# A change to a kernel

A Trainium2 kernel in raw Bass. Each change is traced through the code before it is run; then its result is given, and at the end why.

## The inputs

The reference program's inputs, by name, type and shape:

~~~text
dense_ctx: float32 [1024, 16]
ids: int32 [1024, 39]
tbl_0: float32 [12500, 16]
tbl_1: float32 [12500, 16]
tbl_2: float32 [125000, 16]
tbl_3: float32 [12500, 16]
tbl_4: float32 [1000, 16]
tbl_5: float32 [1250, 16]
tbl_6: float32 [1250, 16]
tbl_7: float32 [12500, 16]
tbl_8: float32 [1250, 16]
tbl_9: float32 [12500, 16]
tbl_10: float32 [125000, 16]
tbl_11: float32 [125000, 16]
tbl_12: float32 [12500, 16]
tbl_13: float32 [1000, 16]
tbl_14: float32 [125000, 16]
tbl_15: float32 [125000, 16]
tbl_16: float32 [125000, 16]
tbl_17: float32 [1000, 16]
tbl_18: float32 [125000, 16]
tbl_19: float32 [1250, 16]
tbl_20: float32 [1250, 16]
tbl_21: float32 [12500, 16]
tbl_22: float32 [1000, 16]
tbl_23: float32 [1000, 16]
tbl_24: float32 [1000, 16]
tbl_25: float32 [1000, 16]
tbl_26: float32 [12500, 16]
tbl_27: float32 [125000, 16]
tbl_28: float32 [1250, 16]
tbl_29: float32 [125000, 16]
tbl_30: float32 [1000, 16]
tbl_31: float32 [1250, 16]
tbl_32: float32 [1000, 16]
tbl_33: float32 [12500, 16]
tbl_34: float32 [12500, 16]
tbl_35: float32 [12500, 16]
tbl_36: float32 [1250, 16]
tbl_37: float32 [1250, 16]
tbl_38: float32 [125000, 16]
W_top1: float32 [400, 512]
b_top1: float32 [512]
W_top2: float32 [512, 256]
b_top2: float32 [256]
W_top3: float32 [256, 1]
L0_rec_f0: float32 [1521, 128]
L0_rec_f1: float32 [4992, 128]
L0_rec_f2: float32 [4992, 128]
~~~

## The kernel

This version passes the check below. Parts that the changes do not touch are left out, as marked.

~~~python
import concourse.bass as bass
from concourse import mybir
from contextlib import ExitStack
FP32 = mybir.dt.float32
F32R = mybir.dt.float32r
I32 = mybir.dt.int32
ALU = mybir.AluOpType
ACT = mybir.ActivationFunctionType
AX = mybir.AxisListType
B, F, D, H = 1024, 39, 16, 128
N1, N2, ND = 512, 256, 16
P = 128
BLK_B = P // D
TILE_B = 4 * BLK_B
QUADS = B // P
# ... lines 16 to 29 stand in the diff
D_OPS = sum(min(4, F - 4 * q) for q in D_PIECES)
PARTS = 4 * len(A_PIECES)
# ... lines 32 to 38 stand in the diff
S_SUM = [x + 7 for x in S_PAIR]
S_G = [2, 12, 22, 32]
S_G_FIRST = [2, 12, 22, 38]
L3_STEP = 3
S_L3 = range(25, 25 + F // L3_STEP)
S_L3_COPY = 38
S_H1 = range(41, 41 + N1 // P)
S_RELU1 = range(45, 47)
S_H2 = range(50, 50 + N2 // P)
S_RELU2 = 52
# ... lines 49 to 61 stand in the diff
            return ctx.enter_context(nc.sbuf_tensor(name, shape, dt))
        def bank(name):
            return ctx.enter_context(nc.psum_tensor(name, [P, 512], FP32))
# ... lines 65 to 87 stand in the diff
        pairs_hi = [sb(f"pairs_hi{i}", [KPART, COLS], F32R) for i in range(2)]
        pairs_lo = [sb(f"pairs_lo{i}", [KPART, COLS], F32R) for i in range(2)]
        cur1_hi = [sb(f"cur1_hi{i}", [P, COLS], F32R) for i in range(2)]
        cur1_lo = [sb(f"cur1_lo{i}", [P, COLS], F32R) for i in range(2)]
# ... lines 92 to 98 stand in the diff
        h2 = sb("h2", [P, N2 // P, P])
        sum2, sum3 = h2[:, 0, :], h2[:, 1, :]
        y = sum1[0:1, :]
        pieces = [bank(f"pieces{i}") for i in range(BANKS)]
        xbank = bank("xbank")
        cur1_bank = bank("cur1_bank")
        gbank = bank("gbank")
        h_sums = [xbank[:, m * P:(m + 1) * P] for m in range(N1 // P)]
        h1_last = [pieces[m][:, 0:P] for m in range(N1 // P)]
        h2_last = [pieces[4][:, m * P:(m + 1) * P] for m in range(N2 // P)]
        w0_raw = partners[1][:, 0:2, :].rearrange("p j c -> p (j c)")[:, 0:PAIRK * H].rearrange(
            "p (k m) -> p k m", m=H)
        w0_swapped = partners[1][:, 2:4, :].rearrange("p j c -> p (j c)")[:, 0:PAIRK * H].rearrange(
            "p (k m) -> p k m", m=H)
        w1_raw = [(parts[i][:, 0:n, :], slice(i * PARTS * H, (i * PARTS + n) * H))
                  for i, n in ((0, PARTS), (1, F - PARTS))]
        shift_rows = G[0:F].rearrange("p t f b -> p (t f b)")[:, 0:PAIRK * KPART].rearrange(
            "p (k r) -> p k r", r=KPART)
        x_wide = t["x_wide"]
        const_loaded = sem("const_loaded")
        w0_loaded = sem("w0_loaded")
# ... lines 120 to 125 stand in the diff
        w0_lo_ready = sem("w0_lo_ready")
# ... lines 127 to 137 stand in the diff
        pairs_ready = sem("pairs_ready")
        pairs_hi_ready = sem("pairs_hi_ready")
        pairs_lo_ready = sem("pairs_lo_ready")
        pairs_used = sem("pairs_used")
        cur1_hi_ready = sem("cur1_hi_ready")
        cur1_lo_ready = sem("cur1_lo_ready")
        sum1_ready = sem("sum1_ready")
        l2d_ready = sem("l2d_ready")
        l2a_ready = sem("l2a_ready")
        acc_done = sem("acc_done")
        prod_done = sem("prod_done")
# ... lines 149 to 155 stand in the diff
        l3_copied = sem("l3_copied")
        h1_ready = sem("h1_ready")
        h1_copied = sem("h1_copied")
        h2_ready = sem("h2_ready")
        h2_copied = sem("h2_copied")
        y_ready = sem("y_ready")
        y_copied = sem("y_copied")
        out_stored = sem("out_stored")
        block = ctx.enter_context(nc.Block())
        def wait(eng, s, value):
            if not isinstance(value, int) or value > 0:
                eng.wait_ge(s, value)
        def value(eng, v):
            if not isinstance(v, int):
                eng.compute_val(v)
            return v
        def over_quads(eng, quad):
            quad(0, True, False)
            with eng.Fori(1, QUADS - 1) as u:
                quad(u, False, False)
# ... lines 176 to 186 stand in the diff
                         t["w0"][0:whole, :].rearrange("(k p) m -> p k m", p=KPART)).then_inc(w0_loaded, 16)
            sp.dma_start(w0_raw[0:LAST_ROWS, PAIRK - 1, :], t["w0"][whole:, :]).then_inc(w0_loaded, 16)
            sp.dma_start(w0_swapped[F:KPART, 0, :], t["w0_swapped"][0:KPART - F, :]).then_inc(w0_loaded, 16)
            sp.dma_start(w0_swapped[:, 1:PAIRK - 1, :], t["w0_swapped"][KPART - F:whole - F, :].rearrange(
# ... lines 191 to 252 stand in the diff
                pool.wait_ge(acc_done, (g + 1) * D_OPS)
                pool.tensor_tensor(v[:, 0:8], v[:, 0:8], v[:, 8:16], ALU.add).then_inc(tree_done, 1)
                pool.wait_ge(tree_done, g * TREE + 1)
                pool.tensor_tensor(v[:, 0:4], v[:, 0:4], v[:, 4:8], ALU.add).then_inc(tree_done, 1)
# ... lines 257 to 324 stand in the diff
                    f = 4 * q + r
# ... lines 326 to 336 stand in the diff
                wait(act, pairs_used, g - 1)
                nc.scalar.activation(pairs_hi[buf][0:rows, :], pairs[buf][0:rows, :], ACT.Copy
                                     ).then_inc(pairs_hi_ready, 1)
            def copy_cur1_hi(tile, i):
                act.wait_ge(pairs_used, (tile + 1) * PAIRK)
                wait(act, l2d_ready, (tile - 1) * 4 * len(D_PIECES))
                nc.scalar.activation(cur1_hi[i % 2][:], cur1_bank[:], ACT.Copy).then_inc(cur1_hi_ready, 1)
            def copy_g(u, n):
                g = u * BLOCKS + n
                act.wait_ge(g_ready, g + 1)
# ... lines 347 to 353 stand in the diff
                wait(act, y_ready, u)
                nc.scalar.activation(sum2.rearrange("p (t b) -> p t b", b=TILE_B), G[:, :, F, :], ACT.Copy)
                nc.scalar.activation(sum3, xbank[:, 0:P], ACT.Copy).then_inc(l3_copied, 1)
            def relu1(u, half, sums=h_sums):
                act.wait_ge(h1_ready, u + 1)
                wait(act, h2_ready, u)
                for m in range(half * N1 // P // 2, (half + 1) * N1 // P // 2):
                    last = nc.scalar.activation(h1[:, m, :], sums[m], ACT.Relu,
                                                bias=bt1[:, m:m + 1])
                last.then_inc(h1_copied, 1)
            def relu2(u, sums=h_sums):
                act.wait_ge(h2_ready, u + 1)
                act.wait_ge(h1_ready, u + 1)
                for m in range(N2 // P):
                    last = nc.scalar.activation(h2[:, m, :], sums[m], ACT.Relu,
                                                bias=bt2[:, m:m + 1])
                last.then_inc(h2_copied, 1)
            def copy_y(u):
                act.wait_ge(y_ready, u + 1)
                nc.scalar.activation(sum1[0:1, bass.ds(u * P, P)], xbank[0:1, 0:P], ACT.Copy).then_inc(y_copied, 1)
            act.wait_ge(w1_loaded, 2 * 16)
            for part, cols in w1_raw:
                last = nc.scalar.activation(w1_hi[:, cols], part.rearrange("p f m -> p (f m)"), ACT.Copy)
            last.then_inc(w1_hi_ready, 1)
            act.wait_ge(w0_summed, 1)
# ... lines 379 to 394 stand in the diff
                    for s in range(4 * PIECES):
                        n, q = 4 * i + s // PIECES, s % PIECES
                        if q in A_PIECES:
# ... lines 398 to 405 stand in the diff
                            elif not first:
                                copy_g(u - 1, BLOCKS + n - G_LAG)
                        at = 4 * PIECES * i + s
                        if not first:
                            if at == S_L3_COPY:
                                copy_l3(u - 1)
                            if at in S_RELU1:
                                relu1(u - 1, S_RELU1.index(at))
                            if at == S_RELU2:
# ... lines 415 to 422 stand in the diff
            u = QUADS - 1
            for n in range(BLOCKS - G_LAG, BLOCKS):
                copy_g(u, n)
            copy_l3(u)
            relu1(u, 0, h1_last)
# ... lines 428 to 431 left out
        def _(dve):
            def sum_piece(u, n, q):
                g, i = u * BLOCKS + n, D_PIECES.index(q)
                if i == 0:
                    dve.wait_ge(prod_done, g * len(A_PIECES) + 1)
                dve.wait_ge(l2d_ready, g * len(D_PIECES) + i + 1)
                src = pieces[(n * PIECES + q) % BANKS]
                for r in range(min(4, F - 4 * q)):
                    f, e = 4 * q + r, 4 * i + r
                    acc = parts[n % 2][:, r, :]
                    if i > 0 and r % 2 == 0:
                        dve.wait_ge(acc_done, g * D_OPS + min(e - 2, D_OPS))
                    nc.vector.scalar_tensor_tensor(acc, src[:, r * H:(r + 1) * H], x_cols[n // 4][:, n % 4, f:f + 1],
                                                   acc, ALU.mult, ALU.add).then_inc(acc_done, 1)
# ... lines 446 to 459 stand in the diff
                                        ALU.mult).then_inc(pairs_ready, 1)
            def take_pairs_low(tile, i, k):
                g, buf, rows = tile * PAIRK + k, (i * PAIRK + k) % 2, rows_of(k)
                dve.wait_ge(pairs_hi_ready, g + 1)
                wait(dve, pairs_used, g - 1)
                nc.vector.tensor_tensor(pairs_lo[buf][0:rows, :], pairs[buf][0:rows, :],
                                        pairs_hi[buf][0:rows, :].bitcast(FP32), ALU.subtract
                                        ).then_inc(pairs_lo_ready, 1)
            def take_cur1(tile, col, i):
# ... lines 469 to 471 left out
                nc.vector.tensor_reduce(sum1[:, bass.ds(col, TILE_B)],
                                        cur1_bank[:].rearrange("p (b d) -> p b d", d=D), AX.X, ALU.add
                                        ).then_inc(sum1_ready, 1)
            def add_last_parts():
                g, v, out4 = QUADS * BLOCKS - 1, parts[(BLOCKS - 1) % 2], tails[(BLOCKS - 1) % 2]
                dve.wait_ge(prod_done, (g + 1) * len(A_PIECES))
                dve.wait_ge(acc_done, (g + 1) * D_OPS)
                nc.vector.tensor_tensor(v[:, 0:8], v[:, 0:8], v[:, 8:16], ALU.add).then_inc(tree_done, 1)
                dve.wait_ge(tree_done, g * TREE + 1)
                nc.vector.tensor_tensor(v[:, 0:4], v[:, 0:4], v[:, 4:8], ALU.add).then_inc(tree_done, 1)
                dve.wait_ge(cur2_ready, g - 1)
                dve.wait_ge(tree_done, g * TREE + 2)
                nc.vector.tensor_tensor(out4[:], v[:, 0:4], v[:, 16:20], ALU.add).then_inc(tree_done, 1)
            def halve_tails(u, n):
                g, v = u * BLOCKS + n, tails[n % 2]
                dve.wait_ge(tree_done, (g + 1) * TREE)
                nc.vector.tensor_tensor(v[:, 0:2], v[:, 0:2], v[:, 2:4], ALU.add).then_inc(halved, 1)
            def finish_cur2(u, n):
                g, v = u * BLOCKS + n, tails[n % 2]
                wait(dve, g_ready, g - 1)
                dve.wait_ge(halved, g + 1)
                nc.vector.tensor_tensor(cur2[n % 2][:], v[:, 0], v[:, 1], ALU.add).then_inc(cur2_ready, 1)
# ... lines 494 to 496 left out
            for rows, ks in ((KPART, slice(0, PAIRK - 1)), (LAST_ROWS, slice(PAIRK - 1, PAIRK))):
                last = nc.vector.tensor_tensor(w0_raw[0:rows, ks, :], w0_raw[0:rows, ks, :], w0_swapped[0:rows, ks, :],
                                               ALU.add)
            last.then_inc(w0_summed, 1)
            dve.wait_ge(w0_hi_ready, 1)
            for rows, ks in ((KPART, slice(0, PAIRK - 1)), (LAST_ROWS, slice(PAIRK - 1, PAIRK))):
                last = nc.vector.tensor_tensor(w0_lo[0:rows, ks, :], w0_raw[0:rows, ks, :],
                                               w0_hi[0:rows, ks, :].bitcast(FP32), ALU.subtract)
            last.then_inc(w0_lo_ready, 1)
            dve.wait_ge(w1_hi_ready, 1)
            for part, cols in w1_raw:
                last = nc.vector.tensor_tensor(w1_lo[:, cols], part.rearrange("p f m -> p (f m)"),
                                               w1_hi[:, cols].bitcast(FP32), ALU.subtract)
            last.then_inc(w1_lo_ready, 1)
            make_first_pairs(0)
            for k in range(1, PAIRK):
                make_first_pairs(k)
                take_pairs_low(0, 0, k - 1)
            take_pairs_low(0, 0, PAIRK - 1)
            take_cur1(0, 0, 0)
            def quad(u, first, last):
                for i in range(TILES):
                    tile, more = u * TILES + i, not (last and i == TILES - 1)
                    for s in range(4 * PIECES):
# ... lines 521 to 523 left out
                        if q in (Q_HALVE, Q_FINISH):
# ... lines 525 to 527 left out
                            elif not first:
                                step(u - 1, BLOCKS + n - 2)
                        if more and s in S_PAIR:
                            make_pairs(tile + 1, i + 1, S_PAIR.index(s))
                        if more and s in S_LOW:
                            take_pairs_low(tile + 1, i + 1, S_LOW.index(s))
                        if more and s == S_SUM[-1] + 2:
                            take_cur1(tile + 1, (tile + 1) * TILE_B, i + 1)
            over_quads(dve, quad)
            halve_tails(QUADS - 1, BLOCKS - 2)
            finish_cur2(QUADS - 1, BLOCKS - 2)
            add_last_parts()
            halve_tails(QUADS - 1, BLOCKS - 1)
# ... lines 541 to 557 stand in the diff
            def sum_pairs(tile, i, k):
                g, buf, rows = tile * PAIRK + k, (i * PAIRK + k) % 2, rows_of(k)
                pe.wait_ge(pairs_lo_ready, g + 1)
                if k == 0:
                    wait(pe, cur1_lo_ready, tile)
                    wait(pe, sum1_ready, tile)
                hi, lo = pairs_hi[buf][0:rows, :], pairs_lo[buf][0:rows, :]
                nc.tensor.matmul(cur1_bank[:], w0_hi[0:rows, k, :], hi, start=k == 0, stop=False)
                nc.tensor.matmul(cur1_bank[:], w0_lo[0:rows, k, :], hi, start=False, stop=False)
                nc.tensor.matmul(cur1_bank[:], w0_hi[0:rows, k, :], lo, start=False, stop=k == PAIRK - 1
                                 ).then_inc(pairs_used, 1)
            def layer2_piece(u, n, q):
                width = min(4, F - 4 * q) * H
                dst = pieces[(n * PIECES + q) % BANKS]
                g, back = (u * BLOCKS + n, q - BANKS) if q >= BANKS else (u * BLOCKS + n - 1, q - BANKS + PIECES)
                if back in D_PIECES:
                    wait(pe, acc_done, g * D_OPS + min(4 * (D_PIECES.index(back) + 1), D_OPS))
                else:
                    wait(pe, prod_done, g * len(A_PIECES) + A_PIECES.index(back) + 1)
                lo, hi = cur1_lo[n // 4 % 2], cur1_hi[n // 4 % 2]
                cols = slice(n % 4 * P, (n % 4 + 1) * P)
                ws = slice(4 * q * H, 4 * q * H + width)
                nc.tensor.matmul(dst[:, 0:width], hi[:, cols], w1_hi[:, ws], start=True, stop=False)
                nc.tensor.matmul(dst[:, 0:width], hi[:, cols], w1_lo[:, ws], start=False, stop=False)
                nc.tensor.matmul(dst[:, 0:width], lo[:, cols], w1_hi[:, ws], start=False, stop=True
                                 ).then_inc(l2d_ready if q in D_PIECES else l2a_ready, 1)
# ... lines 584 to 597 stand in the diff
                    last.then_inc(l3_ready, 1)
            def top1_early(u, m, sums):
                dst, ms = sums[m], slice(m * P, (m + 1) * P)
# ... lines 601 to 607 stand in the diff
                last = nc.tensor.matmul(dst, wt1[:, 2, ms], sum3, start=False, stop=True)
                if m == N1 // P - 1:
                    last.then_inc(h1_ready, 1)
            def top2(u, m, sums=h_sums):
                pe.wait_ge(h1_copied, (u + 1) * 2)
                for k in range(N1 // P):
                    last = nc.tensor.matmul(sums[m], wt2[:, k, m * P:(m + 1) * P], h1[:, k, :],
                                            start=k == 0, stop=k == N1 // P - 1)
                if m == N2 // P - 1:
                    last.then_inc(h2_ready, 1)
            def top3(u):
                pe.wait_ge(h2_copied, u + 1)
                for k in range(N2 // P):
                    last = nc.tensor.matmul(xbank[0:1, 0:P], wt3[:, k:k + 1], h2[:, k, :], start=k == 0,
                                            stop=k == N2 // P - 1)
                last.then_inc(y_ready, 1)
            def warm_up(count, bank):
# ... lines 625 to 642 stand in the diff
                    shift_first(k + ahead)
# ... lines 644 to 661 stand in the diff
                            if n >= G_LAG:
                                make_g(u, n - G_LAG)
                            elif not first:
                                make_g(u - 1, BLOCKS + n - G_LAG)
# ... lines 666 to 672 stand in the diff
                                top1_early(u - 1, S_H1.index(at), h_sums)
                                top1_late(u - 1, S_H1.index(at), h_sums)
                            if at in S_H2:
                                top2(u - 1, S_H2.index(at))
                            if at == S_Y:
                                top3(u - 1)
            over_quads(pe, quad)
            u = QUADS - 1
            pe.wait_ge(cur1_lo_ready, QUADS * TILES)
            pe.wait_ge(sum1_ready, QUADS * TILES)
            warm_up(4, cur1_bank)
            make_g(u, BLOCKS - 3)
            warm_up(4, cur1_bank)
            make_g(u, BLOCKS - 2)
            pe.wait_ge(acc_done, QUADS * BLOCKS * D_OPS)
            pe.wait_ge(prod_done, QUADS * BLOCKS * len(A_PIECES))
            for m in range(N1 // P):
                top1_early(u, m, h1_last)
            warm_up(5, cur1_bank)
            make_g(u, BLOCKS - 1)
            for step in range(F // L3_STEP):
                layer3(u, step, QUADS * TILES)
            pe.wait_ge(l3_copied, u + 1)
            for m in range(N1 // P):
# ... lines 697 to 700 left out
def kernel(**inputs):
    import numpy as np
    import concourse.bacc as bacc
    from concourse.bass_utils import run_bass_kernel_spmd
    i = np.arange(F)
# ... lines 706 to 735 stand in the diff
~~~

## The check

Each version is built for the chip and then run in the instruction-level simulator with its race detector on. The run must end, and the outputs must be finite and agree with the reference within bounds. A version can fail by a data race, a semaphore race, a deadlock, NaN or inf, wrong values, a read of memory that it has not written, or a refusal by the build. The simulator fills memory that was never written with NaN and refuses most reads of bytes that still belong to an earlier tile. The race detector takes semaphore waits and drains, with what follows from them, as order. Queue order serves between TensorE's matmuls and transposes, except in the row-tile case below; on another engine it does not order a compute instruction's write after an earlier compute instruction's read, whatever the distance. It also counts as data races, when nothing orders them, two engines on one PSUM bank and 32-partition quadrant, reads included; two matmuls from different row tiles of one tiling mode into one bank and quadrant; and two Pool instructions in which different Q7 cores both read or both write the same 16 partitions, the cores being counted from each operand's start partition. A wait on an engine's compute instruction covers its earlier compute instructions. Most reads of SBUF or PSUM bytes last written under another tensor's name are refused, padding included.

## Change 1, to the kernel above

~~~diff
--- before.py
+++ after.py
@@ -16,14 +16,14 @@
 TILES, BLOCKS = 4, 16
 COLS = 4 * P
 REP = 3
-ONE = REP * F
-ROW = ONE + 1
 FX = F + 1
 KPART = REP * F
 SHIFTS = F // 2 + 1
 PAIRK = (SHIFTS + REP - 1) // REP
 LAST_ROWS = (SHIFTS - REP * (PAIRK - 1)) * F
 XT_ROWS = 2 * F
+X_STEP = XT_ROWS
+X_LOADS, WIDE_STORES, DIAG_LOADS = 1, 3, BLK_B
 PIECES = 10
 A_PIECES = [0, 2, 4, 6, 8]
 D_PIECES = [1, 3, 5, 7, 9]
@@ -32,7 +32,6 @@
 WARM_UP = 14
 TREE = 3
 BANKS = 5
-S_T = [14, 20, 30, 20]
 S_PAIR = [3 + 4 * k for k in range(PAIRK)]
 S_HIGH = [x + 1 for x in S_PAIR]
 S_LOW = [x + 2 for x in S_PAIR]
@@ -49,13 +48,13 @@
 S_Y = 55
 G_LAG = 3
 Q_HALVE, Q_FINISH = 7, 8
-GATHER_BLOCKS = 14
-EARLY = 7
-AHEAD = 27
-S_ROWS = [7, 11, 15]
+FIELDS = 4
+GATHERS = (F + FIELDS - 1) // FIELDS
+WIDE = F + 20
+S_X = [14, 20, 30, 20]
 def rows_of(k):
     return KPART if k < PAIRK - 1 else LAST_ROWS
-def cin_kernel(nc, t, tables, out):
+def cin_kernel(nc, t, out):
     ctx = ExitStack()
     with ctx:
         def sb(name, shape, dt=FP32):
@@ -65,23 +64,22 @@
         def sem(name):
             return ctx.enter_context(nc.semaphore(name))
         ident = sb("ident", [P, P])
-        blockmask = sb("blockmask", [P, BLK_B])
         w0_hi = sb("w0_hi", [KPART, PAIRK, H], F32R)
         w0_lo = sb("w0_lo", [KPART, PAIRK, H], F32R)
         w1_hi = sb("w1_hi", [P, F * H], F32R)
         w1_lo = sb("w1_lo", [P, F * H], F32R)
         w2 = sb("w2", [P, F, H])
-        wt1 = sb("wt1", [P, 3, N1])
-        wt1_dense = sb("wt1_dense", [ND, N1])
+        wt1 = sb("wt1", [P, 4, N1])
         wt2 = sb("wt2", [P, N1 // P, N2])
         wt3 = sb("wt3", [P, N2 // P])
         bt1 = sb("bt1", [P, N1 // P])
         bt2 = sb("bt2", [P, N2 // P])
-        dense = sb("dense", [ND, B])
-        ids = sb("ids", [P, QUADS, F], I32)
-        emb = sb("emb", [P, F, D])
-        emb_rows = sb("emb_rows", [P, D, ROW])
-        x_cols = [sb(f"x_cols{i}", [P, 4, ROW]) for i in range(TILES)]
+        dense = sb("dense", [P, B])
+        ids = sb("ids", [P, B // TILE_B, GATHERS], I32)
+        first_row = sb("first_row", [P, GATHERS], I32)
+        rows = [sb(f"rows{i}", [P, GATHERS], I32) for i in range(2)]
+        emb = [sb(f"emb{i}", [P, GATHERS, D]) for i in range(2)]
+        x_cols = [sb(f"x_cols{i}", [P, 4, FX]) for i in range(TILES)]
         x_rep = [sb(f"x_rep{i}", [KPART, COLS]) for i in range(2)]
         partners = [sb(f"partners{i}", [KPART, PAIRK, COLS]) for i in range(2)]
         pairs = [sb(f"pairs{i}", [KPART, COLS]) for i in range(2)]
@@ -92,7 +90,7 @@
         parts = [sb(f"parts{i}", [P, PARTS, H]) for i in range(2)]
         tails = [sb(f"tails{i}", [P, 4, H]) for i in range(2)]
         cur2 = [sb(f"cur2_{i}", [P, H]) for i in range(2)]
-        x_diag = [sb(f"x_diag{i}", [P, FX, BLK_B]) for i in range(2)]
+        x_diag = [sb(f"x_diag{i}", [P, 4, BLK_B, FX]) for i in range(2)]
         G = sb("G", [P, TILES, FX, TILE_B])
         sum1 = sb("sum1", [P, B])
         h1 = sb("h1", [P, N1 // P, P])
@@ -120,6 +118,7 @@
         w1_loaded = sem("w1_loaded")
         top_loaded = sem("top_loaded")
         ids_loaded = sem("ids_loaded")
+        first_row_loaded = sem("first_row_loaded")
         zeros_set = sem("zeros_set")
         w0_summed = sem("w0_summed")
         w0_hi_ready = sem("w0_hi_ready")
@@ -127,11 +126,11 @@
         w1_hi_ready = sem("w1_hi_ready")
         w1_lo_ready = sem("w1_lo_ready")
         gathered = sem("gathered")
-        rows_copied = sem("rows_copied")
+        rows_ready = sem("rows_ready")
         ones_set = sem("ones_set")
-        x_loaded = [sem(f"x_loaded{i}") for i in range(TILES)]
+        x_rep_loaded = [sem(f"x_rep_loaded{i}") for i in range(2)]
         transposed = sem("transposed")
-        x_rep_ready = sem("x_rep_ready")
+        x_cols_ready = sem("x_cols_ready")
         first_partners = sem("first_partners")
         wide_stored = sem("wide_stored")
         partners_loaded = [sem(f"partners_loaded{i}") for i in range(2)]
@@ -149,7 +148,8 @@
         tree_done = sem("tree_done")
         halved = sem("halved")
         cur2_ready = sem("cur2_ready")
-        x_diag_ready = sem("x_diag_ready")
+        diag_cleared = sem("diag_cleared")
+        x_diag_loaded = [sem(f"x_diag_loaded{i}") for i in range(2)]
         g_ready = sem("g_ready")
         g_copied = sem("g_copied")
         l3_ready = sem("l3_ready")
@@ -176,11 +176,11 @@
             quad(QUADS - 1, False, True)
         @block.sync
         def _(sp):
-            sp.dma_start(ids[:], t["ids"].rearrange("(u p) f -> p u f", p=P)).then_inc(ids_loaded, 16)
+            sp.dma_start(ids[:], t["ids"]).then_inc(ids_loaded, 16)
+            sp.dma_start(first_row[:], t["first_row"]).then_inc(first_row_loaded, 16)
             for part, cols in w1_raw:
                 sp.dma_start(part, t["w1"][cols, :].rearrange("(f g) m -> g f m", g=H)).then_inc(w1_loaded, 16)
             sp.dma_start(ident[:], t["ident"]).then_inc(const_loaded, 16)
-            sp.dma_start(blockmask[:], t["blockmask"]).then_inc(const_loaded, 16)
             sp.dma_start(shift_rows, t["shift_rows"]).then_inc(const_loaded, 16)
             whole = KPART * (PAIRK - 1)
             sp.dma_start(w0_raw[:, 0:PAIRK - 1, :],
@@ -191,62 +191,80 @@
                 "(k p) m -> p k m", p=KPART)).then_inc(w0_loaded, 16)
             sp.dma_start(w0_swapped[0:LAST_ROWS, PAIRK - 1, :], t["w0_swapped"][whole - F:, :]
                          ).then_inc(w0_loaded, 16)
-            sp.dma_start(w2[:], t["w2"].rearrange("(f g) m -> g f m", g=H)).then_inc(top_loaded, 16)
-            sp.dma_start(wt1[:], t["wt1"][0:3 * P, :].rearrange("(k p) n -> p k n", p=P)).then_inc(top_loaded, 16)
-            sp.dma_start(wt1_dense[:], t["wt1"][3 * P:3 * P + ND, :]).then_inc(top_loaded, 16)
-            sp.dma_start(wt2[:], t["wt2"].rearrange("(k p) n -> p k n", p=P)).then_inc(top_loaded, 16)
-            sp.dma_start(wt3[:], t["wt3"]).then_inc(top_loaded, 16)
-            sp.dma_start(bt1[:], t["bt1"]).then_inc(top_loaded, 16)
-            sp.dma_start(bt2[:], t["bt2"]).then_inc(top_loaded, 16)
-            sp.dma_start(dense[:], t["dense"]).then_inc(top_loaded, 16)
-            def load_tile(u, i):
-                copied = value(sp, u + 1)
-                diag_used = value(sp, (u - 1) * BLOCKS + 4 * (i + 1))
-                weighed = value(sp, ((u - 1) * BLOCKS + 4 * (i + 1)) * len(A_PIECES))
-                wait(sp, x_diag_ready, diag_used)
-                wait(sp, prod_done, weighed)
-                wait(sp, rows_copied, copied)
-                for j in range(4):
-                    first = i * TILE_B + j * BLK_B
-                    sp.dma_start(x_cols[i][:, j, :], emb_rows[first:first + BLK_B]).then_inc(x_loaded[i], 16)
-            def spread_tile(tile, i):
-                copied, stored = value(sp, tile + 1), value(sp, tile * 16)
-                used = value(sp, (tile - 1) * PAIRK)
-                sp.wait_ge(x_rep_ready, copied)
-                sp.dma_start(x_wide[bass.ds(tile, 1), :, :].rearrange("o r c -> (o r) c"), x_rep[i % 2][0:XT_ROWS, :]
-                             ).then_inc(wide_stored, 16)
+            def store_tile(tile, i):
+                gathers = value(sp, (tile + 1) * GATHERS * 16)
+                flat = x_wide[bass.ds(tile, 1), :, :]
+                src = emb[i % 2]
+                sp.wait_ge(gathered, gathers)
+                whole = bass.AP(flat.tensor, flat.offset, [[D, P], [FIELDS * COLS, GATHERS], [1, D]])
+                sp.dma_start(whole, src[:]).then_inc(wide_stored, 16)
+                some = bass.AP(flat.tensor, flat.offset + (F + 1) * COLS, [[D, (FIELDS - 1) * TILE_B], [1, D]])
+                sp.dma_start(some, src[TILE_B:P, 0, :]).then_inc(wide_stored, 16)
+                more = bass.AP(flat.tensor, flat.offset + (F + FIELDS) * COLS, [[D, P], [FIELDS * COLS, 4], [1, D]])
+                sp.dma_start(more, src[:, 1:5, :]).then_inc(wide_stored, 16)
+            def load_x(tile, i):
+                stored = value(sp, (tile + 1) * WIDE_STORES * 16)
+                used, turned = value(sp, (tile - 1) * PAIRK), value(sp, tile - 1)
                 wait(sp, pairs_ready, used)
+                wait(sp, x_cols_ready, turned)
                 sp.wait_ge(wide_stored, stored)
+                first = x_wide[bass.ds(tile, 1), 0:F, :].rearrange("o r c -> (o r) c")
+                for r in range(REP):
+                    sp.dma_start(x_rep[i % 2][r * F:(r + 1) * F, :], first).then_inc(x_rep_loaded[i % 2], 16)
+            def load_partners(tile, i):
                 for r in range(REP):
                     steps = len(range(r, SHIFTS, REP))
                     first = x_wide[bass.ds(tile, 1), r:r + F, :].rearrange("o r c -> (o r) c")
                     src = bass.AP(first.tensor, first.offset, [[COLS, F], [REP * COLS, steps], [1, COLS]])
                     sp.dma_start(partners[i % 2][r * F:(r + 1) * F, 0:steps, :], src
                                  ).then_inc(partners_loaded[i % 2], 16)
-            load_tile(0, 0)
-            load_tile(0, 1)
+            def load_diag(tile, i):
+                turned, used = value(sp, tile + 1), value(sp, (tile - 1) * 4)
+                sp.wait_ge(x_cols_ready, turned)
+                wait(sp, g_ready, used)
+                for b in range(BLK_B):
+                    at = slice(b * D, (b + 1) * D)
+                    sp.dma_start(x_diag[i % 2][at, :, b, :], x_cols[i][at]).then_inc(x_diag_loaded[i % 2], 16)
+            store_tile(0, 0)
+            load_x(0, 0)
+            sp.dma_start(w2[:], t["w2"].rearrange("(f g) m -> g f m", g=H)).then_inc(top_loaded, 16)
+            sp.dma_start(wt1[:], t["wt1"].rearrange("(k p) n -> p k n", p=P)).then_inc(top_loaded, 16)
+            sp.dma_start(wt2[:], t["wt2"].rearrange("(k p) n -> p k n", p=P)).then_inc(top_loaded, 16)
+            sp.dma_start(wt3[:], t["wt3"]).then_inc(top_loaded, 16)
+            sp.dma_start(bt1[:], t["bt1"]).then_inc(top_loaded, 16)
+            sp.dma_start(bt2[:], t["bt2"]).then_inc(top_loaded, 16)
+            sp.dma_start(dense[:], t["dense"]).then_inc(top_loaded, 16)
+            store_tile(1, 1)
+            load_x(1, 1)
             sp.wait_ge(w0_lo_ready, 1)
-            spread_tile(1, 1)
+            load_partners(1, 1)
+            sp.wait_ge(diag_cleared, 2)
+            load_diag(0, 0)
             def quad(u, first, last):
-                load_tile(u, 2)
-                spread_tile(u * TILES + 2, 2)
-                load_tile(u, 3)
-                spread_tile(u * TILES + 3, 3)
-                if not last:
-                    load_tile(u + 1, 0)
-                    load_tile(u + 1, 1)
-                    spread_tile((u + 1) * TILES, 0)
-                    spread_tile((u + 1) * TILES + 1, 1)
+                for i in range(TILES):
+                    tile, ahead = u * TILES + i, not (last and i >= TILES - 2)
+                    if ahead:
+                        store_tile(tile + 2, (i + 2) % TILES)
+                        load_x(tile + 2, (i + 2) % TILES)
+                        load_partners(tile + 2, (i + 2) % TILES)
+                    if not (last and i == TILES - 1):
+                        load_diag(tile + 1, (i + 1) % TILES)
             over_quads(sp, quad)
             sp.wait_ge(y_copied, QUADS)
             sp.dma_start(out, y).then_inc(out_stored, 16)
             sp.wait_ge(out_stored, 16)
         @block.gpsimd
         def _(pool):
-            def gather(u, f):
+            def find_rows(tile, i):
+                wait(pool, gathered, value(pool, (tile - 1) * GATHERS * 16))
+                wait(pool, wide_stored, value(pool, (tile - 1) * WIDE_STORES * 16))
+                pool.tensor_tensor(rows[i % 2][:], ids[:, bass.ds(tile, 1), :].rearrange("p o j -> p (o j)"),
+                                   first_row[:], ALU.add).then_inc(rows_ready, 1)
+                pool.wait_ge(rows_ready, value(pool, tile + 1))
+            def gather(tile, i, j):
                 pool.indirect_dma_start(
-                    emb[:, f, :], None, tables[f],
-                    bass.IndirectOffsetOnAxis(ap=next_ids[:, f:f + 1], axis=0)).then_inc(gathered, 16)
+                    emb[i % 2][:, j, :], None, t["table"],
+                    bass.IndirectOffsetOnAxis(ap=rows[i % 2][:, j:j + 1], axis=0)).then_inc(gathered, 16)
             def add_parts(u, n):
                 g, v, out4 = u * BLOCKS + n, parts[n % 2], tails[n % 2]
                 pool.wait_ge(prod_done, (g + 1) * len(A_PIECES))
@@ -257,68 +275,41 @@
                 wait(pool, cur2_ready, g - 1)
                 pool.wait_ge(tree_done, g * TREE + 2)
                 pool.tensor_tensor(out4[:], v[:, 0:4], v[:, 16:20], ALU.add).then_inc(tree_done, 1)
-            def make_x_diag(u, n):
-                g = u * BLOCKS + n
-                wait(pool, g_ready, g - 1)
-                x = x_cols[n // 4][:, n % 4, ONE - F:ONE + 1]
-                pool.tensor_tensor(x_diag[n % 2][:], x.unsqueeze(2).to_broadcast([P, FX, BLK_B]),
-                                   blockmask[:].unsqueeze(1).to_broadcast([P, FX, BLK_B]), ALU.mult
-                                   ).then_inc(x_diag_ready, 1)
-            next_ids = sb("next_ids", [P, F], I32)
-            ids_moved = sem("ids_moved")
-            def move_ids(u):
-                pool.tensor_copy(next_ids[:], ids[:, u, :]).then_inc(ids_moved, 1)
-                pool.wait_ge(ids_moved, u + 1)
-            pool.memset(emb_rows[:, :, ONE:ONE + 1], 1.0).then_inc(ones_set, 1)
             pool.wait_ge(ids_loaded, 16)
-            move_ids(0)
-            for f in range(F):
-                gather(0, f)
-            pool.wait_ge(gathered, F * 16)
-            pool.wait_ge(rows_copied, 1)
-            move_ids(1)
-            for f in range(AHEAD):
-                gather(1, f)
+            pool.wait_ge(first_row_loaded, 16)
+            for tile in range(2):
+                find_rows(tile, tile)
+                for j in range(GATHERS):
+                    gather(tile, tile, j)
+                if tile == 0:
+                    for i in range(2):
+                        pool.memset(x_diag[i][:], 0.0).then_inc(diag_cleared, 1)
+                    for i in range(TILES):
+                        pool.memset(x_cols[i][:, :, F:FX], 1.0).then_inc(ones_set, 1)
+            find_rows(2, 2)
+            for j in range(GATHERS):
+                gather(2, 2, j)
+            find_rows(3, 3)
             def quad(u, first, last):
-                for n in range(0 if first else -EARLY, BLOCKS - EARLY):
-                    k = n + EARLY
-                    if first:
-                        shares = range(min(F, AHEAD + 2 * n), min(F, AHEAD + 2 * n + 2))
-                    elif k > 0 and not last:
-                        shares = range(min(F, F * (k - 1) // GATHER_BLOCKS), min(F, F * k // GATHER_BLOCKS))
-                    else:
-                        shares = ()
-                    for f in shares:
-                        gather(u + 1, f)
-                    add_parts(u, n)
-                    if k == 0 and not last:
-                        pool.wait_ge(gathered, (u + 1) * F * 16)
-                        pool.wait_ge(rows_copied, u + 1)
-                        move_ids(u + 1)
-                    make_x_diag(u, n)
-            pool.wait_ge(const_loaded, 3 * 16)
+                for n in range(BLOCKS):
+                    i, k = n // 4, n % 4
+                    tile = u * TILES + i + 3
+                    if not (last and i >= 1):
+                        for j in range(GATHERS * k // 4, GATHERS * (k + 1) // 4):
+                            gather(tile, i + 3, j)
+                    if k == 3 and not last:
+                        find_rows(tile + 1, i + 4)
+                    if not (last and n == BLOCKS - 1):
+                        add_parts(u, n)
             over_quads(pool, quad)
-            for n in range(BLOCKS - EARLY, BLOCKS - 1):
-                add_parts(QUADS - 1, n)
-                make_x_diag(QUADS - 1, n)
-            make_x_diag(QUADS - 1, BLOCKS - 1)
         @block.scalar
         def _(act):
-            def copy_rows(u, r):
-                if r == 0:
-                    act.wait_ge(gathered, (u + 1) * F * 16)
-                    for i in range(TILES):
-                        wait(act, x_loaded[i], u * 4 * 16)
-                last = nc.scalar.activation(emb_rows[:, :, r * F:(r + 1) * F], emb[:].rearrange("p f d -> p d f"),
-                                            ACT.Copy)
-                if r == REP - 1:
-                    last.then_inc(rows_copied, 1)
             def weigh_piece(u, n, q):
                 g, i = u * BLOCKS + n, A_PIECES.index(q)
                 k = g * len(A_PIECES) + i
                 if i == 0:
                     wait(act, tree_done, (g - 1) * TREE)
-                    act.wait_ge(x_loaded[n // 4], (u + 1) * 4 * 16)
+                    act.wait_ge(x_cols_ready, u * TILES + n // 4 + 1)
                 act.wait_ge(l2a_ready, k + 1)
                 src = pieces[(n * PIECES + q) % BANKS]
                 for r in range(4):
@@ -326,11 +317,15 @@
                     last = nc.scalar.activation(parts[n % 2][:, 4 * i + r, :], src[:, r * H:(r + 1) * H], ACT.Copy,
                                                 scale=x_cols[n // 4][:, n % 4, f:f + 1])
                 last.then_inc(prod_done, 1)
-            def copy_x_rep(tile, i):
+            def copy_x_cols(tile, i):
                 act.wait_ge(transposed, tile + 1)
-                wait(act, pairs_ready, (tile - 1) * PAIRK)
-                wait(act, wide_stored, (tile - 2) * 16)
-                nc.scalar.activation(x_rep[i % 2][:], xbank[0:KPART, :], ACT.Copy).then_inc(x_rep_ready, 1)
+                wait(act, acc_done, (tile - 3) * 4 * D_OPS)
+                if i >= 2:
+                    wait(act, x_diag_loaded[i % 2], (tile - i) // 2 * 16 * DIAG_LOADS)
+                else:
+                    wait(act, x_diag_loaded[i % 2], (tile - i - 2) // 2 * 16 * DIAG_LOADS)
+                src = xbank[:, 0:4 * X_STEP].rearrange("p (j f) -> p j f", f=X_STEP)
+                nc.scalar.activation(x_cols[i][:, :, 0:F], src[:, :, 0:F], ACT.Copy).then_inc(x_cols_ready, 1)
             def take_pairs_high(tile, i, k):
                 g, buf, rows = tile * PAIRK + k, (i * PAIRK + k) % 2, rows_of(k)
                 act.wait_ge(pairs_ready, g + 1)
@@ -347,7 +342,7 @@
                 if n == 0:
                     wait(act, l3_copied, u)
                 dst = G[:, n // 4, :, (n % 4) * BLK_B:(n % 4 + 1) * BLK_B]
-                nc.scalar.activation(dst, gbank[:, 0:FX * BLK_B].rearrange("p (f b) -> p f b", b=BLK_B),
+                nc.scalar.activation(dst, gbank[:, 0:FX * BLK_B].rearrange("p (b f) -> p f b", f=FX),
                                      ACT.Copy).then_inc(g_copied, 1)
             def copy_l3(u):
                 act.wait_ge(l3_ready, u + 1)
@@ -379,16 +374,13 @@
             nc.scalar.activation(w0_hi[:, 0:PAIRK - 1, :], w0_raw[:, 0:PAIRK - 1, :], ACT.Copy)
             nc.scalar.activation(w0_hi[0:LAST_ROWS, PAIRK - 1, :], w0_raw[0:LAST_ROWS, PAIRK - 1, :], ACT.Copy
                                  ).then_inc(w0_hi_ready, 1)
-            act.wait_ge(ones_set, 1)
-            for r in range(REP):
-                copy_rows(0, r)
-            copy_x_rep(0, 0)
-            copy_x_rep(1, 1)
+            act.wait_ge(ones_set, TILES)
+            copy_x_cols(0, 0)
             for k in range(PAIRK):
                 take_pairs_high(0, 0, k)
             copy_cur1_hi(0, 0)
             act.wait_ge(w1_lo_ready, 1)
-            act.wait_ge(top_loaded, 8 * 16)
+            act.wait_ge(top_loaded, 7 * 16)
             def quad(u, first, last):
                 for i in range(TILES):
                     tile, more = u * TILES + i, not (last and i == TILES - 1)
@@ -398,8 +390,8 @@
                             weigh_piece(u, n, q)
                         if more and s in S_HIGH:
                             take_pairs_high(tile + 1, i + 1, S_HIGH.index(s))
-                        if s == S_T[i] + 1 and not (last and i >= TILES - 2):
-                            copy_x_rep(tile + 2, i + 2)
+                        if more and s == S_X[i] + 1:
+                            copy_x_cols(tile + 1, (i + 1) % TILES)
                         if s - 1 in (S_G_FIRST if i == 0 else S_G):
                             if n >= G_LAG:
                                 copy_g(u, n - G_LAG)
@@ -415,8 +407,6 @@
                                 relu2(u - 1)
                             if at - 1 == S_Y:
                                 copy_y(u - 1)
-                        if i == 2 and s in S_ROWS and not last:
-                            copy_rows(u + 1, S_ROWS.index(s))
                         if more and s == S_SUM[-1] + 1:
                             copy_cur1_hi(tile + 1, i + 1)
             over_quads(act, quad)
@@ -446,14 +436,14 @@
             def make_pairs(tile, i, k):
                 g, buf, rows = tile * PAIRK + k, (i * PAIRK + k) % 2, rows_of(k)
                 if k == 0:
-                    dve.wait_ge(x_rep_ready, tile + 1)
+                    dve.wait_ge(x_rep_loaded[i % 2], (tile - i % 2) * 8 * REP + 16 * REP)
                     dve.wait_ge(partners_loaded[i % 2], (tile - i % 2) * 8 * REP + i % 2 * 16 * REP)
                 wait(dve, pairs_lo_ready, g - 1)
                 nc.vector.tensor_tensor(pairs[buf][0:rows, :], partners[i % 2][0:rows, k, :], x_rep[i % 2][0:rows, :],
                                         ALU.mult).then_inc(pairs_ready, 1)
             def make_first_pairs(k):
                 rows = rows_of(k)
-                dve.wait_ge(x_rep_ready, 1)
+                dve.wait_ge(x_rep_loaded[0], 16 * REP)
                 dve.wait_ge(first_partners, k + 1)
                 wait(dve, pairs_lo_ready, k - 1)
                 nc.vector.tensor_tensor(pairs[k % 2][0:rows, :], pieces[k % BANKS][0:rows, :], x_rep[0][0:rows, :],
@@ -541,17 +531,18 @@
             finish_cur2(QUADS - 1, BLOCKS - 1)
         @block.tensor
         def _(pe):
-            def transpose_x(tile, u, i, first=True):
-                pe.wait_ge(x_loaded[i], (u + 1) * 4 * 16)
-                wait(pe, x_rep_ready, tile)
-                if i == 3 and not first:
-                    pe.wait_ge(y_copied, u)
+            def transpose_x(tile, i, first=True):
+                pe.wait_ge(x_rep_loaded[i % 2], (tile - i % 2) * 8 * REP + 16 * REP)
+                wait(pe, x_cols_ready, tile)
+                if i == 2 and not first:
+                    pe.wait_ge(y_copied, (tile - i) // TILES)
                 for j in range(4):
-                    last = nc.tensor.transpose(xbank[0:KPART, j * P:(j + 1) * P], x_cols[i][:, j, 0:KPART], ident[:])
+                    last = nc.tensor.transpose(xbank[:, j * X_STEP:(j + 1) * X_STEP],
+                                               x_rep[i % 2][0:XT_ROWS, j * P:(j + 1) * P], ident[0:XT_ROWS, 0:XT_ROWS])
                 last.then_inc(transposed, 1)
             def shift_first(k):
                 if k == 0:
-                    pe.wait_ge(x_rep_ready, 1)
+                    pe.wait_ge(x_rep_loaded[0], 16 * REP)
                 wait(pe, pairs_ready, k - BANKS + 1)
                 nc.tensor.matmul(pieces[k % BANKS][0:rows_of(k), :], shift_rows[:, k, 0:rows_of(k)], x_rep[0][0:F, :],
                                  start=True, stop=True).then_inc(first_partners, 1)
@@ -584,14 +575,16 @@
             def make_g(u, n):
                 g = u * BLOCKS + n
                 pe.wait_ge(cur2_ready, g + 1)
-                pe.wait_ge(x_diag_ready, g + 1)
+                if n % 4 == 0:
+                    tile = u * TILES + n // 4
+                    pe.wait_ge(x_diag_loaded[n // 4 % 2], (tile - n // 4 % 2) * 8 * DIAG_LOADS + 16 * DIAG_LOADS)
                 wait(pe, g_copied, g)
-                nc.tensor.matmul(gbank[:, 0:FX * BLK_B], cur2[n % 2][:], x_diag[n % 2][:].rearrange("p f b -> p (f b)"),
+                nc.tensor.matmul(gbank[:, 0:FX * BLK_B], cur2[n % 2][:], x_diag[n // 4 % 2][:, n % 4].rearrange("p b f -> p (b f)"),
                                  start=True, stop=True).then_inc(g_ready, 1)
             def layer3(u, step, tiles):
                 if step == 0:
                     pe.wait_ge(g_copied, (u + 1) * BLOCKS)
-                    pe.wait_ge(x_rep_ready, tiles)
+                    pe.wait_ge(x_cols_ready, tiles)
                 for f in range(step * L3_STEP, (step + 1) * L3_STEP):
                     last = nc.tensor.matmul(xbank[:, 0:P], w2[:, f, :], G[:, :, f, :], start=f == 0, stop=f == F - 1)
                 if step == F // L3_STEP - 1:
@@ -601,7 +594,7 @@
                 if m == 0:
                     pe.wait_ge(sum1_ready, (u + 1) * TILES)
                 nc.tensor.matmul(dst, wt1[:, 0, ms], sum1[:, bass.ds(u * P, P)], start=True, stop=False)
-                nc.tensor.matmul(dst, wt1_dense[:, ms], dense[:, bass.ds(u * P, P)], start=False, stop=False)
+                nc.tensor.matmul(dst, wt1[:, 3, ms], dense[:, bass.ds(u * P, P)], start=False, stop=False)
             def top1_late(u, m, sums):
                 dst, ms = sums[m], slice(m * P, (m + 1) * P)
                 nc.tensor.matmul(dst, wt1[:, 1, ms], sum2, start=False, stop=False)
@@ -625,18 +618,16 @@
                 for _ in range(count):
                     nc.tensor.matmul(bank[:], w1_hi[:, 0:P], w1_hi[:, 0:512], start=True, stop=True)
             pe.wait_ge(w1_hi_ready, 1)
-            pe.wait_ge(gathered, F * 16)
+            pe.wait_ge(gathered, GATHERS * 16)
             warm_up(WARM_UP, pieces[0])
-            pe.wait_ge(const_loaded, 3 * 16)
-            transpose_x(0, 0, 0)
-            warm_up(4, pieces[0])
-            pe.wait_ge(w0_hi_ready, 1)
-            pe.wait_ge(w0_lo_ready, 1)
+            pe.wait_ge(const_loaded, 2 * 16)
             ahead = BANKS
             for k in range(ahead):
                 shift_first(k)
                 if k == 1:
-                    transpose_x(1, 0, 1)
+                    transpose_x(0, 0)
+            pe.wait_ge(w0_hi_ready, 1)
+            pe.wait_ge(w0_lo_ready, 1)
             for k in range(PAIRK):
                 sum_pairs(0, 0, k)
                 if k + ahead < PAIRK:
@@ -644,18 +635,17 @@
             warm_up(6, pieces[4])
             pe.wait_ge(w1_hi_ready, 1)
             pe.wait_ge(w1_lo_ready, 1)
-            pe.wait_ge(top_loaded, 8 * 16)
+            pe.wait_ge(top_loaded, 7 * 16)
             def quad(u, first, last):
                 for i in range(TILES):
                     tile, more = u * TILES + i, not (last and i == TILES - 1)
-                    nu, ni = (u, i + 2) if i < TILES - 2 else (u + 1, i + 2 - TILES)
                     pe.wait_ge(cur1_hi_ready, tile + 1)
                     pe.wait_ge(cur1_lo_ready, tile + 1)
                     for s in range(4 * PIECES):
                         n, q = 4 * i + s // PIECES, s % PIECES
                         layer2_piece(u, n, q)
-                        if s == S_T[i] and not (last and i >= TILES - 2):
-                            transpose_x(tile + 2, nu, ni, first)
+                        if more and s == S_X[i]:
+                            transpose_x(tile + 1, (i + 1) % TILES, first)
                         if more and s in S_SUM:
                             sum_pairs(tile + 1, i + 1, S_SUM.index(s))
                         if s in (S_G_FIRST if i == 0 else S_G):
@@ -666,7 +656,7 @@
                         at = 4 * PIECES * i + s
                         if not first:
                             if at in S_L3:
-                                layer3(u - 1, S_L3.index(at), u * TILES + 3)
+                                layer3(u - 1, S_L3.index(at), u * TILES + 2)
                             if at in S_H1:
                                 if at == S_H1[0]:
                                     pe.wait_ge(l3_copied, u)
@@ -706,30 +696,37 @@
     w0 = np.asarray(inputs["L0_rec_f0"])
     rows = np.concatenate([i * F + (i + s) % F for s in range(SHIFTS)])
     swapped = np.concatenate([(i + s) % F * F + i for s in range(1, SHIFTS)])
-    blockmask = np.repeat(np.eye(BLK_B, dtype=np.float32), D, axis=0)
+    field = np.minimum(np.arange(GATHERS * FIELDS), F) % F
+    tables = [np.asarray(inputs[f"tbl_{f}"]) for f in range(F)]
+    begins = np.concatenate([[0], np.cumsum([len(v) for v in tables])[:-1]]).astype(np.int32)
+    by_field = np.asarray(inputs["ids"]).reshape(B // TILE_B, TILE_B, F)[:, :, field]
+    ids = by_field.reshape(B // TILE_B, TILE_B, GATHERS, FIELDS).transpose(3, 1, 0, 2).reshape(P, B // TILE_B, GATHERS)
+    first_row = np.repeat(begins[field].reshape(GATHERS, FIELDS).T, TILE_B, axis=0)
+    wt1 = np.zeros((4 * P, N1), np.float32)
+    wt1[0:3 * P + ND] = np.asarray(inputs["W_top1"])
+    dense = np.zeros((P, B), np.float32)
+    dense[0:ND] = np.asarray(inputs["dense_ctx"]).T
     k, row = np.arange(PAIRK)[:, None], np.arange(KPART)[None, :]
     source = (row % F + REP * k + row // F) % F
     shift_rows = (np.arange(F)[:, None, None] == source).astype(np.float32)
     def by_partition(v):
         return np.ascontiguousarray(np.asarray(v).reshape(-1, P).T)
     arrays = {
-        "ids": np.asarray(inputs["ids"]),
+        "ids": np.ascontiguousarray(ids), "first_row": np.ascontiguousarray(first_row),
         "w0": w0[rows], "w0_swapped": w0[swapped],
         "w1": np.asarray(inputs["L0_rec_f1"]), "w2": np.asarray(inputs["L0_rec_f2"]),
-        "wt1": np.asarray(inputs["W_top1"]), "bt1": by_partition(inputs["b_top1"]),
+        "wt1": wt1, "bt1": by_partition(inputs["b_top1"]),
         "wt2": np.asarray(inputs["W_top2"]), "bt2": by_partition(inputs["b_top2"]),
         "wt3": by_partition(inputs["W_top3"]),
-        "dense": np.ascontiguousarray(np.asarray(inputs["dense_ctx"]).T),
-        "ident": np.eye(P, dtype=np.float32), "blockmask": blockmask,
-        "shift_rows": shift_rows,
+        "dense": dense,
+        "ident": np.eye(P, dtype=np.float32),
+        "shift_rows": shift_rows, "table": np.concatenate(tables, axis=0),
     }
-    for f in range(F):
-        arrays[f"tbl_{f}"] = np.asarray(inputs[f"tbl_{f}"])
     nc = bacc.Bacc("TRN2", target_bir_lowering=False, num_devices=1)
     t = {k: nc.dram_tensor(f"in_{k}", v.shape, mybir.dt.from_np(v.dtype), kind="ExternalInput").ap()
          for k, v in arrays.items()}
-    t["x_wide"] = nc.dram_tensor("x_wide", (B // TILE_B, XT_ROWS, COLS), FP32, kind="Internal").ap()
+    t["x_wide"] = nc.dram_tensor("x_wide", (B // TILE_B, WIDE, COLS), FP32, kind="Internal").ap()
     out = nc.dram_tensor("out", (1, B), FP32, kind="ExternalOutput").ap()
-    cin_kernel(nc, t, [t[f"tbl_{f}"] for f in range(F)], out)
+    cin_kernel(nc, t, out)
     r = run_bass_kernel_spmd(nc, [{f"in_{k}": v for k, v in arrays.items()}], core_ids=[0])
     return r.results[0]["out"].reshape(B, 1)
~~~

### Trace

1. The diff, hunk by hunk.
 - Constants: `ONE`, `ROW`, `S_T`, `AHEAD` and others go. `FIELDS=4`, `GATHERS=10`, `WIDE=59`, `X_STEP=78`, `WIDE_STORES=3`, `DIAG_LOADS=8` and `S_X` come.
 - SBUF: `emb_rows`, `blockmask` and `wt1_dense` go. `wt1` has 4 slabs and `dense` 128 rows. `first_row`, `rows[2]` and `emb[2]` come. `x_cols` shrinks and `x_diag` holds a tile.
 - Semaphores: `rows_copied`, `x_loaded`, `x_rep_ready` and `x_diag_ready` go. `rows_ready`, `x_rep_loaded[2]`, `x_cols_ready`, `diag_cleared` and `x_diag_loaded[2]` come. `gathered` stays single.
 - SP: `store_tile`, `load_x`, `load_partners`, `load_diag`.
 - Pool: `find_rows`, per-tile gathers, memsets.
 - ACT: `copy_x_cols` replaces `copy_rows` and `copy_x_rep`; `copy_g` is reordered.
 - DVE: waits renamed to `x_rep_loaded`.
 - PE: `transpose_x` reads `x_rep` and writes `xbank`; `make_g` waits per tile.
 - Host: one joined table, permuted ids, padded arrays.

2. Space and layout. `x_diag` grows from 2*40*8*4 = 2560 to 2*4*8*40*4 = 10240 bytes. `x_cols` falls from 4*4*118*4 = 7552 to 2560, and `emb_rows` frees 16*118*4 = 7552. `wt1` with `wt1_dense` keeps its 4 slabs of 2048 bytes. The printed SBUF changes shrink the total, so no space question arises.

3. Are all `x_wide` rows written before they are read? Partition p = 32*field + b has offset 16*p, so four fields make four rows of 512. `whole` writes rows 0 to 39, row 39 being field 0 through `np.minimum(..., F) % F`. `some` starts at row 40 with partitions 32 to 127, fields 1 to 3. `more` starts at row 43 with groups 1 to 4, fields 4 to 19, ending at row 58. The largest shift, 19, reads rows 19 to 57. `sp.wait_ge(wide_stored, stored)` with (tile+1)*48 closes this.

4. Can `wide_stored` be met early? Stores of tile 1 are issued only after `load_x(0, 0)` has waited for 48, and this repeats per tile. The Pool wait of (tile-1)*48 therefore sees no mixing of increments.

5. `x_rep` reuse. Tile 2 overwrites `x_rep[0]` after `pairs_ready` 7 and `x_cols_ready` 1. The first closes the DVE reads and, through `first_partners`, the `shift_first` reads; the second closes the transpose. `load_partners` follows the same waits. `partners[1]`, which held raw w0, is filled after `w0_lo_ready`. `x_rep_loaded[0]` is 48 for tile 0 and 2*24+48 = 96 for tile 2, agreeing with `make_pairs`.

6. `x_cols` and `xbank`. Four outputs of 78 columns take 312 of 512 columns, one bank, 78 input rows and 128 output partitions, with a 78 by 78 identity. Transposes fall at positions 14, 60, 110 and 140 of a quad. The one at 60 waits for `y_copied`, after `S_Y` 55. Layer 3 waits for `u * TILES + 2`, the count after the copy at 15. That closes the bank sharing.

7. Is `x_cols[i]` still being read when `copy_x_cols` writes it? Tile 4 waits for `acc_done` through tile 0 and for `x_diag_loaded[0]` at (4-0-2)//2*128 = 128. Tile 6 with i=2 waits for 256, the loads of tiles 0 and 2. `load_diag(2)` cannot start before `g_ready` 4, and `make_g` had waited for 128. ACT's own earlier scale reads are covered by the later `tree_done` waits, since Pool waited for `prod_done` first. The ones column is set under `ones_set` 4. This closes.

8. `x_diag`. Both buffers are cleared before `diag_cleared` 2, and DMAs fill only the diagonal partitions. `make_g` waits once per tile: 128 for tile 0 and 2*64+128 = 256 for tile 2. Its operand is ordered (b f), and `copy_g` reads `gbank` as (b f), so values agree.

9. `find_rows` and its buffers. The add is int32 on Pool into SBUF, legal for that engine, and `rows_ready` tile+1 precedes the gathers. Before rewriting `rows[0]`, tile 2 asks for `gathered` at 1*160. Does 160 mean that tile 0 is complete?

10. The first trips on Pool: `find_rows(0, 0)`, ten `gather(0, 0, j)`, the memsets, then `find_rows(1, 1)`. Its waits have values (1-1)*160 = 0 and (1-1)*48 = 0, and `wait` skips zero. Only `rows_ready` 2 is waited for, which concerns the add. Then ten `gather(1, 1, j)` go out. No instruction on Pool has waited for tile 0's gathers.

11. Twenty DMAs, each `.then_inc(gathered, 16)`, can thus be in flight on one semaphore, able to reach 320. Three waits ask for 160 meanwhile: SP in `store_tile(0, 0)`, PE in `pe.wait_ge(gathered, GATHERS * 16)`, and Pool in `find_rows(2, 2)`. Nine complete gathers of tile 0 plus parts of tile 1's gathers can make 160.

12. Does the shared Pool queue make them finish in order? The Trainium skill's DMA page says that completion is not ordered across the 16 engines, that each engine posts its own +1, and that two in-flight DMAs sharing one semaphore can meet a wait before the earlier one has landed. It asks for one semaphore per in-flight slot. The memsets between the two batches take time but are no wait. The suspicion holds.

13. Before the change, `pool.wait_ge(gathered, F * 16)` stood before the second quad's gathers, and `pool.wait_ge(gathered, (u + 1) * F * 16)` before each later batch. Each of these Pool waits then covered all increments issued so far. The new order removes that.

14. A middle trip repeats it: in `quad(u)`, Pool issues tile 4u+i+3 after `find_rows` waited only for tile 4u+i+1. SP's `store_tile` of 4u+i+2 waits for a count that both tiles can feed. In the last quad gathers stop at tile 31 and the last wait is for 32*160, which is exact.

15. Deadlock: late in tile i of a quad, Pool asks for the store of tile 4u+i+2. SP issues it after `load_diag` of tile 4u+i, which needs only `g_ready` through tile 4u+i-2. `top_loaded` has seven loads and `const_loaded` two, matching the waits. No cycle appears.

16. Ranking: the `gathered` fault exists from the first SP wait on and in every later tile, and does not depend on values. Its consequence, SP reading `emb[0]` before a gather has landed, is a data hazard that follows from the same wait. The forecast is a semaphore race on `gathered`. The doubt is whether the detector credits gathers of one queue with completing in order.

Verdict before the run: it fails with a semaphore race (chance of passing: 24 in 100).

### Result

The version failed with a semaphore race.

~~~text
SemaphoreRace: Pool (I-537) increments semaphore 112:gathered from 160 to 176 and is not ordered after SP (I-64)'s wait for it >= 160, which can be met by Pool (I-499) (incremented it to 16), Pool (I-502) (incremented it to 32), Pool (I-505) (incremented it to 48), Pool (I-508) (incremented it to 64), Pool (I-511) (incremented it to 80), Pool (I-514) (incremented it to 96), Pool (I-517) (incremented it to 112), Pool (I-520) (incremented it to 128), Pool (I-523) (incremented it to 144), Pool (I-526) (incremented it to 160) and also by Pool (I-502) (incremented it to 32), Pool (I-505) (incremented it to 48), Pool (I-508) (incremented it to 64), Pool (I-511) (incremented it to 80), Pool (I-514) (incremented it to 96), Pool (I-517) (incremented it to 112), Pool (I-520) (incremented it to 128), Pool (I-523) (incremented it to 144), Pool (I-526) (incremented it to 160) and this update: on hard
~~~

## Trying a fix

Step 11, with steps 10 and 12, found it: Pool (I-537) is tile 1's first gather raising `gathered` from 160 to 176, while SP (I-64) waits for 160 in `store_tile(0, 0)`. Each `emb` buffer needs its own semaphore, which also mends the steady state of step 14.

~~~diff
--- before.py
+++ after.py
@@ -126,5 +126,5 @@
         w1_hi_ready = sem("w1_hi_ready")
         w1_lo_ready = sem("w1_lo_ready")
-        gathered = sem("gathered")
+        gathered = [sem(f"gathered{i}") for i in range(2)]
         rows_ready = sem("rows_ready")
         ones_set = sem("ones_set")
@@ -193,8 +193,8 @@
                          ).then_inc(w0_loaded, 16)
             def store_tile(tile, i):
-                gathers = value(sp, (tile + 1) * GATHERS * 16)
+                gathers = value(sp, (tile - i % 2) * 8 * GATHERS + 16 * GATHERS)
                 flat = x_wide[bass.ds(tile, 1), :, :]
                 src = emb[i % 2]
-                sp.wait_ge(gathered, gathers)
+                sp.wait_ge(gathered[i % 2], gathers)
                 whole = bass.AP(flat.tensor, flat.offset, [[D, P], [FIELDS * COLS, GATHERS], [1, D]])
                 sp.dma_start(whole, src[:]).then_inc(wide_stored, 16)
@@ -257,5 +257,5 @@
         def _(pool):
             def find_rows(tile, i):
-                wait(pool, gathered, value(pool, (tile - 1) * GATHERS * 16))
+                wait(pool, gathered[i % 2], value(pool, (tile - i % 2) * 8 * GATHERS))
                 wait(pool, wide_stored, value(pool, (tile - 1) * WIDE_STORES * 16))
                 pool.tensor_tensor(rows[i % 2][:], ids[:, bass.ds(tile, 1), :].rearrange("p o j -> p (o j)"),
@@ -265,5 +265,5 @@
                 pool.indirect_dma_start(
                     emb[i % 2][:, j, :], None, t["table"],
-                    bass.IndirectOffsetOnAxis(ap=rows[i % 2][:, j:j + 1], axis=0)).then_inc(gathered, 16)
+                    bass.IndirectOffsetOnAxis(ap=rows[i % 2][:, j:j + 1], axis=0)).then_inc(gathered[i % 2], 16)
             def add_parts(u, n):
                 g, v, out4 = u * BLOCKS + n, parts[n % 2], tails[n % 2]
@@ -619,5 +619,5 @@
                     nc.tensor.matmul(bank[:], w1_hi[:, 0:P], w1_hi[:, 0:512], start=True, stop=True)
             pe.wait_ge(w1_hi_ready, 1)
-            pe.wait_ge(gathered, GATHERS * 16)
+            pe.wait_ge(gathered[0], GATHERS * 16)
             warm_up(WARM_UP, pieces[0])
             pe.wait_ge(const_loaded, 2 * 16)
~~~

`find_rows(tile, ...)` waits for every earlier gather of its parity before tile's gathers go out, so the uncounted increments follow the counted ones. Tiles 2 and 3 ask for 160 there, and their stores ask for 320, as the counts require. One semaphore more is cheap. The remaining risk is a second fault in the new loads or `xbank` sharing that the first one hid; recounting the other parity semaphores and `wide_stored` found none. Chance of passing: 77 in 100.

The patched version passed the check.

The pass confirms that a count per `emb` buffer removes the race and that the recounted waits can be met. The patch cures the fault and keeps both batches in flight; it gives up one semaphore. "Each `emb` buffer needs its own semaphore" is too strict: a Pool wait for each tile's gathers before the next tile's would also do, at the cost of that overlap. The patched version was not run on a chip.

## Why change 1 failed

For a wait for at least a count, an increment that the wait did not count but that can fill the count is safe only when it is ordered after the wait or after the increments that the wait counted. This comes from the race detector's treatment of semaphores. Before the change, `pool.wait_ge(gathered, F * 16)` supplied the second order; the change issues tile 1's gathers with neither.

A chip is open to harm: the Trainium skill's DMA page reports stale data on trn2 when two DMAs in flight share a semaphore. This kernel was not run there.

The trace in hindsight. The forecast was right. Steps 10 to 12 decided it.
Step 15 is false where it says that the load "needs only `g_ready` through tile 4u+i-2". `load_diag` also has `sp.wait_ge(x_cols_ready, turned)`, with value 4u+i+1 for that tile. The absence of a cycle stands, since the patched version keeps these waits and ended.
Step 16 is also false where it puts the fault "in every later tile": the store of tile 31 waits for all 32*160, as step 14 says, so no later increment can fill that count. Step 16's doubt is settled: the detector gives these gathers from Pool no completion order, since its second way to meet the wait leaves out tile 0's first gather.

To carry over. When a change prefetches a second batch of DMAs before the first has been waited for, check each wait on their shared semaphore: if increments of the later batch can fill the count, give each in-flight buffer its own semaphore, or wait for the earlier batch before the later one is issued.
